# A change to a kernel

A Trainium2 kernel in raw Bass. Each change is traced through the code before it is run; then its result is given, and at the end why.

## The inputs

From the reference program:

~~~python
kernel_name = 'mk_xattn_ffn_d2_seqx_r8_f33ca8'
~~~

The reference program's inputs, by name, type and shape:

~~~text
x: float32 [4, 512, 128]
ctx_768: float32 [4, 77, 96]
mask_BxS_bf1: bool [4, 512]
mask_BxS2_bf1: bool [4, 77]
L0_xattn_Wq: float32 [128, 128]
L0_xattn_bq: float32 [128]
L0_xattn_Wk: float32 [96, 128]
L0_xattn_bk: float32 [128]
L0_xattn_Wv: float32 [96, 128]
L0_xattn_bv: float32 [128]
L0_xattn_Wo: float32 [128, 128]
L0_xattn_bo: float32 [128]
L0_ffn_Wr: float32 [128, 8]
L0_ffn_br: float32 [8]
L0_ffn_W1: float32 [8, 128, 512]
L0_ffn_b1: float32 [8, 512]
L0_ffn_W2: float32 [8, 512, 128]
L0_ffn_b2: float32 [8, 128]
L1_xattn_Wq: float32 [128, 128]
L1_xattn_Wk: float32 [96, 128]
L1_xattn_Wv: float32 [96, 128]
L1_xattn_W_film_in: float32 [128, 256]
L1_xattn_b_film_in: float32 [256]
L1_xattn_W_film_out: float32 [128, 256]
L1_xattn_b_film_out: float32 [256]
L1_xattn_g_norm_in: float32 [128]
L1_xattn_b_norm_in: float32 [128]
L1_xattn_g_norm_out: float32 [128]
L1_xattn_b_norm_out: float32 [128]
L1_xattn_g_ffn: float32 [128]
L1_xattn_b_ffn: float32 [128]
L1_xattn_W1: float32 [128, 512]
L1_xattn_b1: float32 [512]
L1_xattn_W2: float32 [512, 128]
L1_xattn_b2: float32 [128]
L1_xattn_log_dt: float32 [128]
L1_xattn_A_re: float32 [128, 64]
L1_xattn_A_im: float32 [128, 64]
L1_xattn_C_re: float32 [128, 64]
L1_xattn_C_im: float32 [128, 64]
L1_xattn_D_skip: float32 [128]
L1_xattn_mod_gate: float32 []
L1_ffn_rhs: float32 [128, 128]
~~~

## The kernel

This version passes the check below. Parts that the changes do not touch are left out, as marked.

~~~python
from contextlib import ExitStack
import numpy as np
import concourse.bass as bass
from concourse import mybir
ALU = mybir.AluOpType
ACT = mybir.ActivationFunctionType
AX = mybir.AxisListType.X
F32 = mybir.dt.float32
BF16 = mybir.dt.bfloat16
U8 = mybir.dt.uint8
P = 128
B, S, D = 4, 512, 128
T = S // P
NK, DK = 77, 96
H0, HD0 = 16, 8
HG = H0 // 2
GROWS = HG * HD0 + HG
VSTEP = GROWS + HD0
VWIDE = HG * VSTEP + GROWS // 4
HP = H0 // 2
H1, HD1 = 4, 32
PIECES = 6
QROWS = PIECES * HD0
MROWS = 2
SROWS = QROWS + MROWS
E8, HC = 8, 4
HID = HC * P
TOPR = 4
NS = 64
CA, CC = 16, 32
DH = 32
ND = D // DH
NB = 2
EPS = 1e-5
SCALE0 = float(HD0) ** -0.5
SCALE1 = 1.0 / float(np.sqrt(np.float32(HD1)))
PICKED = -(2.0 ** 127)
SENTINEL = 2.0 ** 127
MASKED = -1e30
ROUND = 12582912.0
TWO_PI, PI_ = 6.283185, 3.1415925
QMAX = 127.0
W_COLS = [("wq", 128), ("wo", 128), ("wr", 8), ("bq", 1), ("bk", 1), ("bv", 1), ("b1", E8 * HC)]
V_COLS = [("wq1", 128), ("w1f", HID), ("w2f", HID), ("b1f", HC), ("gf", 1), ("bf", 1)]
G_COLS = [("wfi", 256), ("wfo", 256), ("rhsT", 128), ("are", 128), ("aim", 128), ("cre", 128), ("cim", 128)]
C_COLS = [("ident", 128), ("spread", HG * HD0), ("sign", 1), ("cosoff", 1), ("sinoff", 1), ("p1sign", 1), ("cvec", CC), ("avec", CA)]
R_COLS = [("br", E8), ("b2f", D), ("go", D), ("bout", D), ("gate", 1)]
R2_COLS = [("bo", D), ("gi", D), ("bi", D), ("bfi", 2 * D), ("bfo", 2 * D), ("logdt", D), ("dskip", D)]
X_COLS = [("ctxT", B * NK), ("wk", 128), ("wv", 128), ("wk1", 128), ("wv1", 128)]
def offsets(cols):
    at, out = 0, {}
    for name, width in cols:
        out[name] = (at, at + width)
        at += width
    return out, at
def setup_steps():
    return [("setup_k", 0, 0), ("setup_v", 0, 0)]
def kernel_steps():
    out = [("setup_film", 0, b) for b in range(B)] + [("setup_rhs", 0, 0), ("kgen_base", 0, 0)]
    for dh in range(ND):
        out += [("kgen_tables", 0, dh), ("kgen_mm", 0, dh)]
    return out + [("kgen_dft", 0, 0), ("kgen_spec", 0, 0)]
# ... lines 63 to 79 left out
def moe_steps(b):
    out = []
    for e in range(E8 + 1):
        for c in range(HC):
            if e < E8:
                out.append(("moe_up", b, (e, c)))
            if e >= 1:
                out.append(("moe_down", b, (e - 1, c)))
    return out
# ... lines 89 to 101 left out
def tail_steps(b):
    out = [("dft", b, 0), ("spectrum", b, 0), ("idft", b, 0), ("s4_out", b, 0), ("ln_stats", b, "ffn"),
            ("ln_apply", b, "ffn"), ("norm_T", b, "ffn"), ("ffn_up", b, 0), ("ffn_down", b, 0),
            ("ln_stats", b, "out"), ("ln_apply", b, "out"), ("ln_stats", b, "quant"), ("ln_apply", b, "quant"),
            ("quant", b, 0), ("quant_T", b, 0), ("quant_mm", b, 0)]
    return out
ORDER = """
# ... lines 109 to 117 left out
    kind, b, i = step
# ... lines 119 to 161 left out
def streams():
    return {
        "H": setup_steps() + [s for b in range(B) for s in head_steps(b)],
        "O": [s for b in range(B) for s in tail_steps(b)],
        "T": [s for b in range(B) for s in text_steps(b)],
        "K": kernel_steps(),
        "E": [s for b in range(B) for s in moe_steps(b)],
    }
# ... lines 170 to 174 left out
        for _ in range(int(run[1:] or 1)):
# ... lines 176 to 180 left out
    assert all(next(steps, None) is None for steps in left.values())
    return out
FILLS = {"setup_k": 2, "setup_v": 4, "setup_film": 1, "setup_rhs": 2, "norm_T": 1, "q_proj": 1, "smax": 3, "smax_T": 1,
         "score": 1, "attn_norm": 1, "o_proj": 1, "router": 1, "w_T": 1, "b2_add": 1, "text_q": 1, "topk": 1, "am_T": 1, "film": 1,
         "dft": 2, "idft": 1, "ffn_up": HC, "ffn_down": 1, "quant_T": 1, "quant_mm": 1, "kgen_mm": 1, "kgen_dft": 2}
SIDE = 4
NPT = 2
def place_fills(order):
    count, held, at, where = [0] * SIDE, set(), 0, {}
    def take(key):
        nonlocal at
        while at % SIDE in held:
            at += 1
        bank = at % SIDE
        where[key] = (bank, count[bank])
        count[bank] += 1
        at += 1
        return bank
    for kind, b, i in order:
# ... lines 200 to 210 left out
G_DVE = (["ra0", "ra1", "ra2", "rf", "rf2", "rs", "ar", "ai", "u", "uk", "r", "u32a", "u32k", "u32", "a32", "om", "om2",
# ... lines 212 to 215 left out
G_POOL = (["f1", "f2", "f3", "f4", "b1", "b2", "b3", "b4", "b5", "b6", "m1", "m2"]
          + [(n, i) for i in range(ND) for n in ("m1", "m2", "t1", "t2", "t3", "t4", "tab")] + ["skip"])
GD = {name: n + 1 for n, name in enumerate(G_DVE)}
GP = {name: n + 1 for n, name in enumerate(G_POOL)}
def GA(i, n):
    return 4 + 5 * i + n
LN_KINDS = ["attn", "moe", "text", "ffn", "out", "quant"]
def recurrent_layers(nc, x, w1, w2, wpack, vpack, cpack, rpack, gpack, r2pack, xpack, dftf, dfti, b2, tmask, vmask, out):
    order = plan()
    FILL = place_fills(order)
# ... lines 226 to 232 left out
    with ExitStack() as ctx:
        def sb(name, shape, dt=F32):
            return ctx.enter_context(nc.sbuf_tensor(name, shape, dt))
        def sem(name):
            return ctx.enter_context(nc.semaphore(name))
        AREA = 11680
        area = sb("area", [P, AREA])
        taken = {"first": 0, "later": 0}
        def view(use, shape, dt=F32):
            n = int(np.prod(shape[1:]))
            words = n if dt == F32 else (n + 1) // 2
            a = taken[use]
            taken[use] += words
            assert taken[use] <= AREA, (use, taken)
            v = area[0:shape[0], a:a + words]
            if dt != F32:
                v = v.bitcast(dt)[:, 0:n]
            names = "abcd"[:len(shape) - 1]
            if len(names) > 1:
                v = v.rearrange("p (" + " ".join(names) + ") -> p " + " ".join(names),
                                **{k: m for k, m in zip(names, shape[1:])})
            return v
        W = sb("W", [P, WN])
        V = sb("V", [P, VN])
        C = sb("C", [P, CN])
        R = sb("R", [P, RN])
        W1 = sb("W1", [P, E8, HID])
        W2 = sb("W2", [P, E8, HC, D])
        FW = sb("FW", [P, 2, 4 * P])
        FI = sb("FI", [P, 4, 2 * P])
# ... lines 263 to 265 left out
        G = view("first", [P, GN])
        R2 = view("first", [P, R2N])
        def wc(name):
            return W[:, wcol[name][0]:wcol[name][1]]
        def vc(name):
            return V[:, vcol[name][0]:vcol[name][1]]
        def cc(name):
            return C[:, ccol[name][0]:ccol[name][1]]
        def rc(name):
            return R[:, rcol[name][0]:rcol[name][1]]
        def gc(name):
            return G[:, gcol[name][0]:gcol[name][1]]
        def r2c(name):
            return R2[:, r2col[name][0]:r2col[name][1]]
        def xc(name):
            return XC[:, xcol[name][0]:xcol[name][1]]
        X = sb("X", [P, B, T, D])
        st = {k: sb("st_" + k, [P, T, 6]) for k in LN_KINDS}
        mv = {k: sb("mv_" + k, [P, T, 2]) for k in LN_KINDS}
        ve = {k: sb("ve_" + k, [P, T]) for k in LN_KINDS}
        rstd = {k: sb("rstd_" + k, [P, T]) for k in LN_KINDS}
        xn_head, xn_tail = sb("xn_head", [P, T, D]), sb("xn_tail", [P, T, D])
        xnorm = {"attn": xn_head, "moe": xn_head, "ffn": xn_tail,
                 "out": sb("xn_out", [P, T, D]), "quant": xn_tail}
# ... lines 290 to 293 left out
        KM = sb("KM", [P, 2, HP, B * NK], BF16)
        KA = sb("KA", [P, HP, B * NK], BF16)
        VS = sb("VS", [NK, B, D])
        VP = sb("VP", [P, 2, VWIDE])
        bo2 = sb("bo2", [P, D])
        bqs = sb("bqs", [P, 1])
        qs = sb("qs", [P, S])
        qr = sb("qr", [P, S])
        Q3 = sb("Q3", [P, 3, S], BF16)
        QA = sb("QA", [P, HP, S], BF16)
        mx = sb("mx", [P, T, H0])
        m2 = sb("M2", [P, MROWS, S], BF16)
        M2 = m2[0:H0]
        ZR = [m2.rearrange("p a s -> p (a s)").bitcast(F32), xnT["attn"]]
        PT = sb("PT", [P, NPT, S])
        OV = qs
        OT = qr
        R14 = sb("R14", [P, T, 14])
        RM = sb("RM", [P, T, 8])
        RR = sb("RR", [P, T, 14])
        RD = sb("RD", [P, T, E8])
        RE = sb("RE", [P, T, E8])
        RS = sb("RS", [P, T, E8])
        RZ = sb("RZ", [P, T])
        RZi = sb("RZi", [P, T])
        RW = sb("RW", [P, 2, T, E8])
        RWT = xnT["attn"][0:E8, :]
        HT = sb("HT", [P, 2, HC, S])
        KB = sb("KB", [P, B, H1, NK])
        VT = sb("VT", [P, B * NK])
        FF = sb("FF", [NK + 1, B, 4 * D])
        ones1 = sb("ones1", [1, P], BF16)
        VMb = sb("VMb", [1, B * NK], BF16)
        TM = sb("TM", [P, B * T])
        rvar = sb("rvar", [P, 5, T])
        xn4 = view("later", [P, T, D])
        QT = view("later", [P, S])
        TOP = sb("TOP", [P, 2, H1, TOPR, 8])
        TW = view("later", [P, H1, NK])
        TE = view("later", [P, 2, H1, NK])
        TZ = sb("TZ", [P, 2, 3, H1])
        AM = sb("AM", [P, 2, NK + 1])
        AMT = sb("AMT", [NK + 1, 2, P])
        FAB = view("later", [P, 2, 2 * D])
        FCD = view("later", [P, 2, T, 2 * D])
        XM = view("later", [P, T, D])
        XR = view("later", [P, 2, NB, D])
        XI = view("later", [P, 2, NB, D])
        YR = view("later", [P, 2, NB, D])
        YI = view("later", [P, 2, NB, D])
        KR = sb("KR", [P, 2, NB, D])
        KI = sb("KI", [P, 2, NB, D])
        KD = sb("KD", [P, 2, NB, D])
        Y2 = view("later", [P, T, D])
        GL = view("later", [P, HC, S])
# ... lines 349 to 362 left out
        FO = sb("FO", [P, T, D])
# ... lines 364 to 367 left out
        KT = view("first", [P, T, D])
        before = taken["first"]
# ... lines 370 to 377 left out
        XC = view("first", [DK, XN_])
# ... lines 379 to 383 left out
        FB = view("first", [1, 4 * D])
# ... lines 385 to 389 left out
        moe_h = [ctx.enter_context(nc.psum_tensor(f"moe_h{i}", [P, 512], F32)) for i in range(2)]
        moe_y = [ctx.enter_context(nc.psum_tensor(f"moe_y{i}", [P, 512], F32)) for i in range(2)]
        side = [ctx.enter_context(nc.psum_tensor(f"side{i}", [P, 512], F32)) for i in range(SIDE)]
# ... lines 393 to 409 left out
        ln_out = {k: sem("ln_out_" + k) for k in LN_KINDS}
        text_r = sem("text_r")
        q_hi, q_res, q_mid, q_low, q_spread = (sem(n) for n in ("q_hi", "q_res", "q_mid", "q_low", "q_spread"))
        m_hi, m_spread = sem("m_hi"), sem("m_spread")
        pv_done, rz_ready, xb_ready = sem("pv_done"), sem("rz_ready"), sem("xb_ready")
        pt_zero = sem("pt_zero")
        r_sc, r_max, r_rep, r_diff, r_exp, r_sel, r_sum, r_inv, r_w = (sem(n) for n in (
            "r_sc", "r_max", "r_rep", "r_diff", "r_exp", "r_sel", "r_sum", "r_inv", "r_w"))
        moe_h_full, moe_h_ready, moe_y_full, moe_y_read = (sem(n) for n in (
            "moe_h_full", "moe_h_ready", "moe_y_full", "moe_y_read"))
        top_max, top_rep, top_diff, top_exp, top_sel, top_z, top_zi, top_w, top_acc = (sem(n) for n in (
            "top_max", "top_rep", "top_diff", "top_exp", "top_sel", "top_z", "top_zi", "top_w", "top_acc"))
        film_mul, xm_ready = sem("film_mul"), sem("xm_ready")
        y_a, yc_a = sem("y_a"), sem("yc_a")
        s4_a, s4_ready = sem("s4_a"), sem("s4_ready")
        x3b_ready = sem("x3b_ready")
        out_a, x5_ready = sem("out_a"), sem("x5_ready")
        q_amax, q_scale, q_inv, q_shift, q_int = (sem(n) for n in ("q_amax", "q_scale", "q_inv", "q_shift", "q_int"))
        out_ready, out_stored = sem("out_ready"), sem("out_stored")
        g_dve, g_act, g_pool = sem("g_dve"), sem("g_act"), sem("g_pool")
        ident = cc("ident")
        def bank(kind, b, i, n=0):
            return side[FILL[(kind, b, i, n)][0]]
        def free_for(pe, kind, b, i, n=0):
            k, m = FILL[(kind, b, i, n)]
            if m > 0:
                pe.wait_ge(side_read[k], m)
            return side[k], side_full[k]
        def filled(eng, kind, b, i, n=0):
            k, m = FILL[(kind, b, i, n)]
            eng.wait_ge(side_full[k], m + 1)
            return side[k], side_read[k]
        def emptied(eng, kind, b, i, n=0):
            k, m = FILL[(kind, b, i, n)]
            eng.wait_ge(side_read[k], m + 1)
        def setup_used(eng):
            eng.wait_ge(k_spread, 16 * 2 * PIECES)
            eng.wait_ge(film_brow, 16 * B)
            for b in range(B):
                emptied(eng, "setup_film", 0, b)
            for n in range(2):
                emptied(eng, "setup_rhs", 0, 0, n)
        def normed(kind, b):
            return xn_text[:, b % 2] if kind == "text" else xnorm[kind][:]
        def pv_used(eng, b, h):
            if h % HG == HG - 1:
                k, m = FILL[("pv", b, 0, h // HG)]
                eng.wait_ge(side_full[k], m + 1)
            else:
                eng.wait_ge(pv_done, b * (H0 - 2) + h + 1 - h // HG)
# ... lines 460 to 521 left out
        def _(pe):
            def transpose4(kind, b, i, src, ready, width=P):
                dst, full = free_for(pe, kind, b, i)
                ready()
                for t in range(T):
                    mm = pe.transpose(dst[0:width, t * P:(t + 1) * P], src(t), ident)
                mm.then_inc(full, 1)
            for kind, b, i in order:
# ... lines 530 to 580 left out
                    def maxima_ready():
                        for t in range(T):
                            for n in range(3):
                                emptied(pe, "smax", b, t, n)
# ... lines 585 to 674 left out
                              start=False, stop=True).then_inc(full, 1)
                if kind == "am_T":
                    dst, full = free_for(pe, kind, b, i)
                    pe.wait_ge(top_acc, H1 * (b * T + i + 1))
                    pe.transpose(dst[0:NK + 1, 0:P], AM[:, i % 2, :], ident).then_inc(full, 1)
                if kind == "film":
                    dst, full = free_for(pe, kind, b, i)
# ... lines 682 to 748 left out
        def _(act):
            for kind, b, i in order:
# ... lines 751 to 801 left out
                if kind == "smax_T":
                    src, _ = filled(act, kind, b, i)
                    if b >= 1:
                        act.wait_ge(m_spread, 16 * 2 * MROWS * b)
                    act.activation(M2[:, 0, :], src[0:H0, :], ACT.Copy).then_inc(m_hi, 1)
                if kind == "score":
                    src, read = filled(act, kind, b, i)
                    n = b * H0 + i
                    if i >= NPT:
                        pv_used(act, b, i - NPT)
                    elif b >= 1:
                        pv_used(act, b - 1, H0 - NPT + i)
                    elif i == 0:
                        act.wait_ge(pt_zero, 1)
                    act.activation(PT[0:NK, i % NPT, :], src[0:NK, :], ACT.Exp).then_inc(read, 1)
                if kind == "attn_sum":
                    src, read = filled(act, "pv", b, 0, i)
                    act.wait_ge(rz_ready, 2 * b + i + 1)
                    act.activation(OV[64 * i:64 * i + 64, :], src[0:64, :], ACT.Copy).then_inc(read, 1)
                if kind == "route_exp":
                    act.wait_ge(r_diff, b + 1)
                    act.activation(RE[:], RD[:], ACT.Exp).then_inc(r_exp, 1)
                if kind == "w_T":
                    src, read = filled(act, kind, b, i)
                    act.activation(RWT[:], src[0:E8, :], ACT.Copy).then_inc(read, 1)
                if kind == "moe_up":
                    e, c = i
# ... lines 829 to 833 left out
                    act.activation(HT[:, m % 2, c, :], moe_h[n % 2][:], ACT.Relu,
                                   bias=wc("b1")[:, e * HC + c:e * HC + c + 1]).then_inc(moe_h_ready, 1)
                if kind == "text_q":
                    src, read = filled(act, kind, b, i)
                    act.activation(QT[:], src[:], ACT.Copy, scale=SCALE1).then_inc(read, 1)
                if kind == "topk" and i[1] == 0:
                    n = b * T + i[0]
                    act.wait_ge(top_diff, n + 1)
                    act.activation(TE[:, n % 2], TE[:, n % 2], ACT.Exp).then_inc(top_exp, 1)
                if kind == "am_T":
                    src, read = filled(act, kind, b, i)
                    act.activation(AMT[:, i % 2, :], src[0:NK + 1, 0:P], ACT.Copy).then_inc(read, 1)
                if kind == "film":
                    src, read = filled(act, kind, b, i)
                    n = b * T + i
                    if n >= 2:
                        act.wait_ge(xm_ready, n - 1)
                    act.activation(FAB[:, i % 2, :], src[:, 0:2 * D], ACT.Copy).then_inc(fab_ready, 1)
                    if b >= 2 and i == 0:
                        act.wait_ge(s4_a, b - 1)
# ... lines 854 to 888 left out
        def _(dve):
# ... lines 890 to 893 left out
            dve.memset(minus_half[:], -0.5).then_inc(const_ready, 1)
            dve.memset(AM[:, :, NK:NK + 1], 1.0).then_inc(const_ready, 1)
            dve.memset(ones1[:], 1.0).then_inc(const_ready, 1)
            dve.memset(KA[32:64], 1.0).then_inc(ones_ready, 1)
            dve.memset(KA[96:128], 1.0).then_inc(ones_ready, 1)
            dve.memset(PT[64:P], 0.0).then_inc(pt_zero, 1)
            def replaced(b, t, r, h):
                if r == 0 and h == H1 - 1:
                    emptied(dve, "topk", b, t)
                else:
                    dve.wait_ge(top_rep, (b * T + t) * (TOPR * H1 - 1) + r * H1 + h + (r == 0))
            def gelem(name, ins):
                ins.then_inc(g_dve, 1)
                dve.wait_ge(g_dve, GD[name])
            for kind, b, i in order:
                if kind == "setup_k":
                    dve.wait_ge(w_in, 16)
                    dve.tensor_copy(bvb[:], wc("bv").broadcast_to((P, P))).then_inc(v_bias, 1)
                    dve.wait_ge(k_pieces, 1)
                    dve.tensor_tensor(kr[:], kf[:], K3[:, 0, :], ALU.subtract).then_inc(k_ready, 1)
# ... lines 914 to 934 left out
                if kind == "ln_stats":
# ... lines 936 to 956 left out
                    dve.wait_ge(ln_mv[i], b + 1)
                    dve.tensor_scalar(ve[i][:], mv[i][:, :, 1], EPS, None, ALU.add).then_inc(ln_ve[i], 1)
                if kind == "ln_apply":
                    src = {"attn": X[:, b], "moe": X[:, b], "text": X[:, b], "ffn": X3b[:], "out": X4[:],
                           "quant": xnorm["out"][:]}[i]
                    dve.wait_ge(ln_rstd[i], b + 1)
                    for t in range(T):
                        ins = dve.tensor_scalar(normed(i, b)[:, t, :], src[:, t, :], mv[i][:, t, 0:1], rstd[i][:, t:t + 1],
                                                ALU.subtract, ALU.mult)
                    ins.then_inc(ln_out[i], 1)
                    if i == "out":
                        dve.wait_ge(ln_out["out"], b + 1)
                        y = xnorm["out"][:]
                        dve.tensor_tensor(y, y, rc("go").unsqueeze(1).broadcast_to((P, T, D)), ALU.mult).then_inc(out_a, 1)
                        dve.wait_ge(out_a, 2 * b + 1)
                        dve.tensor_tensor(y, y, rc("bout").unsqueeze(1).broadcast_to((P, T, D)), ALU.add).then_inc(out_a, 1)
                        dve.wait_ge(out_a, 2 * b + 2)
                        dve.tensor_tensor(y, y, X[:, b], ALU.add).then_inc(x5_ready, 1)
                    if i == "text":
                        dve.wait_ge(text_r, 5 * (b + 1))
                        for t in range(T):
                            ins = dve.tensor_scalar(xn4[:, t, :], src[:, t, :], mv[i][:, t, 0:1], rvar[:, 4, t:t + 1],
                                                    ALU.subtract, ALU.mult)
                        ins.then_inc(ln_out[i], 1)
                if kind == "smax":
                    for n in range(3):
                        src, read = filled(dve, kind, b, i, n)
                        heads = min(6, H0 - 6 * n)
                        dve.tensor_reduce(mx[:, i, 6 * n:6 * n + heads], src[:, 0:heads * NK].rearrange("p (h k) -> p h k", k=NK),
                                          AX, ALU.max, negate=True).then_inc(read, 1)
                if kind == "smax_T":
                    src, read = filled(dve, kind, b, i)
                    dve.wait_ge(m_hi, b + 1)
                    dve.tensor_tensor(M2[:, 1, :], src[0:H0, :], M2[:, 0, :], ALU.subtract).then_inc(read, 1)
                if kind == "attn_sum":
                    src, _ = filled(dve, "pv", b, 0, i)
                    if b >= 1:
                        emptied(dve, "attn_norm", b - 1, 0)
                    dve.reciprocal(ZR[i][64:GROWS, :], src[64:GROWS, :]).then_inc(rz_ready, 1)
                if kind == "attn_norm":
                    src, read = filled(dve, kind, b, i)
                    emptied(dve, "pv", b, 0, 0)
                    emptied(dve, "pv", b, 0, 1)
                    dve.tensor_tensor(OT[:], src[:], OV[:], ALU.mult).then_inc(read, 1)
                if kind == "o_proj":
                    src, read = filled(dve, kind, b, i)
                    dve.wait_ge(xb_ready, b + 1)
                    dve.tensor_tensor(X[:, b].rearrange("p t d -> p (t d)"), src[:], X[:, b].rearrange("p t d -> p (t d)"),
                                      ALU.add).then_inc(read, 1)
# ... lines 1006 to 1047 left out
                if kind == "topk":
                    t, r = i
                    n = b * T + t
                    a = n % 2
                    if r == 0:
                        src, read = filled(dve, kind, b, t)
                    for h in range(H1):
                        s = src[:, h * NK:(h + 1) * NK] if r == 0 else TW[:, h, :]
                        if r > 0:
                            replaced(b, t, r - 1, h)
                        dve.max(TOP[:, a, h, r, :], s).then_inc(top_max, 1)
                    if r == 0:
                        dve.wait_ge(top_max, (n * TOPR + 1) * H1)
                        dve.tensor_tensor(TE[:, a], src[:, 0:H1 * NK].rearrange("p (h k) -> p h k", h=H1),
                                          TOP[:, a, :, 0, 0:1].broadcast_to((P, H1, NK)), ALU.subtract)\
                           .then_inc(top_diff, 1)
                    for h in range(H1):
                        s = src[:, h * NK:(h + 1) * NK] if r == 0 else TW[:, h, :]
                        if r > 0:
                            dve.wait_ge(top_max, (n * TOPR + r) * H1 + h + 1)
                        dve.match_replace(TW[:, h, :], TOP[:, a, h, r, :], s, PICKED)\
                           .then_inc(read if r == 0 and h == H1 - 1 else top_rep, 1)
                if kind == "topw":
                    n = b * T + i
                    a = n % 2
                    replaced(b, i, TOPR - 1, H1 - 1)
                    dve.wait_ge(top_exp, n + 1)
                    dve.scalar_tensor_tensor(TE[:, a], TW[:], PICKED, TE[:, a], ALU.is_equal, ALU.mult).then_inc(top_sel, 1)
                    dve.wait_ge(top_sel, n + 1)
                    dve.tensor_reduce(TZ[:, a, 0, :], TE[:, a], AX, ALU.add).then_inc(top_z, 1)
                    dve.wait_ge(top_z, n + 1)
                    dve.reciprocal(TZ[:, a, 1, :], TZ[:, a, 0, :]).then_inc(top_zi, 1)
                    dve.wait_ge(top_zi, n + 1)
                    if n == 0:
                        dve.wait_ge(tm_ready, 1)
                    dve.tensor_scalar(TZ[:, a, 2, :], TZ[:, a, 1, :], TM[:, n:n + 1], 1.0 / H1, ALU.mult, ALU.mult)\
                       .then_inc(top_w, 1)
                    dve.wait_ge(top_w, n + 1)
                    if n >= 2:
                        k, m = FILL[("am_T", (n - 2) // T, (n - 2) % T, 0)]
                        dve.wait_ge(side_full[k], m + 1)
                    for h in range(H1):
                        if h == 0:
                            dve.tensor_scalar(AM[:, a, 0:NK], TE[:, a, h, :], TZ[:, a, 2, h:h + 1], None, ALU.mult)\
                               .then_inc(top_acc, 1)
                        else:
                            dve.wait_ge(top_acc, n * H1 + h)
                            dve.scalar_tensor_tensor(AM[:, a, 0:NK], TE[:, a, h, :], TZ[:, a, 2, h:h + 1], AM[:, a, 0:NK],
                                                     ALU.mult, ALU.add).then_inc(top_acc, 1)
                if kind == "spectrum":
                    emptied(dve, "dft", b, 0, 0)
                    emptied(dve, "dft", b, 0, 1)
                    if b == 0:
                        dve.wait_ge(g_dve, GD["spec"])
                    def bc(k, c, dist):
                        return k[:, c, dist:dist + 1, :].broadcast_to((P, NB, D))
# ... lines 1104 to 1132 left out
                    dve.tensor_tensor(X3b[:], X3b[:], normed("text", b), ALU.add).then_inc(s4_ready, 1)
# ... lines 1134 to 1155 left out
                if kind == "quant_mm":
# ... lines 1157 to 1162 left out
                        ins = dve.scalar_tensor_tensor(FO[:, t, :], src[:, t * P:(t + 1) * P], qa[:, 1, t:t + 1],
                                                       rbc[:], ALU.mult, ALU.mult)
                    ins.then_inc(read, 1)
                    emptied(dve, kind, b, i)
                    dve.tensor_tensor(FO[:], FO[:], xnorm["out"][:], ALU.add).then_inc(out_ready, 1)
                if kind == "setup_rhs":
                    dve.wait_ge(v_in, 32)
                    emptied(dve, "setup_v", 0, 0, 3)
# ... lines 1171 to 1254 left out
        def _(pool):
            def gelem(name, ins):
                ins.then_inc(g_pool, 1)
                pool.wait_ge(g_pool, GP[name])
# ... lines 1259 to 1264 left out
            for kind, b, i in order:
# ... lines 1266 to 1281 left out
                if kind == "v_place":
# ... lines 1283 to 1286 left out
                        pv_used(pool, b - 1, H0 - 1)
                    for g in range(2):
                        v = VP[:, g, 0:HG * VSTEP].rearrange("p (h w) -> p h w", w=VSTEP)
                        ins = pool.tensor_copy(v[0:NK, :, 0:HD0],
                                               VS[:, b, 64 * g:64 * g + 64].rearrange("p (h d) -> p h d", h=HG))
                    ins.then_inc(v_placed, 1)
                if kind == "attn_norm":
                    if b == 0:
                        emptied(pool, "setup_v", 0, 0, 2)
                    pool.wait_ge(ln_out["attn"], b + 1)
                    pool.tensor_tensor(X[:, b], X[:, b], bo2[:].unsqueeze(1).broadcast_to((P, T, D)), ALU.add)\
                        .then_inc(xb_ready, 1)
                if kind == "film":
                    n = b * T + i
                    pool.wait_ge(fab_ready, n + 1)
                    pool.wait_ge(ln_out["text"], 2 * (b + 1))
                    if b >= 1 and i == 0:
                        for q in range(2):
                            emptied(pool, "dft", b - 1, 0, q)
                    pool.tensor_tensor(XM[:, i, :], xn4[:, i, :], FAB[:, i % 2, 0:D], ALU.mult).then_inc(film_mul, 1)
                    pool.wait_ge(film_mul, n + 1)
                    pool.tensor_tensor(XM[:, i, :], XM[:, i, :], FAB[:, i % 2, D:2 * D], ALU.add).then_inc(xm_ready, 1)
                if kind == "spectrum":
                    emptied(pool, "dft", b, 0, 0)
                    emptied(pool, "dft", b, 0, 1)
                    if b == 0:
                        pool.wait_ge(g_dve, GD["spec"])
                    def bc(k, c, dist):
                        return k[:, c, dist:dist + 1, :].broadcast_to((P, NB, D))
# ... lines 1316 to 1324 left out
                if kind == "ffn_up":
                    pool.wait_ge(s4_ready, b + 1)
                    pool.wait_ge(ln_out["ffn"], b + 1)
                    pool.tensor_tensor(X3b[:], X3b[:], rc("b2f").unsqueeze(1).broadcast_to((P, T, D)), ALU.add)\
                        .then_inc(x3b_ready, 1)
                if kind == "setup_film" and i == 0:
                    pool.wait_ge(v_in, 32)
                    pool.wait_ge(r_in, 32)
                    gate = rc("gate")
# ... lines 1334 to 1383 left out
def kernel(**inputs):
# ... lines 1385 to 1387 left out
    def col(v):
        return v.reshape(-1, P).T
    def twice(m):
        return np.concatenate([m.T, m.T], 0)
    def parity(m):
        return m.reshape(-1, HP, 2, HD0).transpose(0, 2, 3, 1).reshape(-1, D)
# ... lines 1394 to 1408 left out
    L = 4 * P
# ... lines 1410 to 1422 left out
    cpack = np.concatenate([np.eye(P), spread, np.where(p % 2, -1.0, 1.0)[:, None], np.where(top, 0.25, 0.0)[:, None],
                            np.where(top, 0.0, 0.25)[:, None], np.where(top, 2.0, -2.0)[:, None],
                            np.tile(np.arange(CC), (P, 1)), np.tile(np.arange(CA), (P, 1))], 1).astype(np.float32)
    ins = {"x": a["x"], "w1": a["L0_ffn_W1"], "w2": a["L0_ffn_W2"], "wpack": wpack, "vpack": vpack, "cpack": cpack,
           "rpack": rpack, "gpack": gpack, "r2pack": r2pack, "xpack": xpack, "dftf": dftf, "dfti": dfti,
           "b2": a["L0_ffn_b2"], "tmask": a["mask_BxS_bf1"].view(np.uint8).reshape(B * T, P).T,
           "vmask": a["mask_BxS2_bf1"].view(np.uint8).reshape(1, B * NK)}
    nc = bacc.Bacc("TRN2", target_bir_lowering=False, num_devices=1)
    arrays, args = {}, []
    for name, v in ins.items():
        v = np.ascontiguousarray(v)
        arrays["in_" + name] = v
        args.append(nc.dram_tensor("in_" + name, v.shape, mybir.dt.from_np(v.dtype), kind="ExternalInput").ap())
    args.append(nc.dram_tensor("out_dram", (B, S, D), F32, kind="ExternalOutput").ap())
# ... lines 1437 to 1440 left out
~~~

## The check

Each version is built for the chip and then run in the instruction-level simulator with its race detector on. The run must end, and the outputs must be finite and agree with the reference within bounds. A version can fail by a data race, a semaphore race, a deadlock, NaN or inf, wrong values, a read of memory that it has not written, or a refusal by the build. The simulator fills memory that was never written with NaN and refuses most reads of bytes that still belong to an earlier tile.

## Change 1, to the kernel above

~~~diff
--- before.py
+++ after.py
@@ -294,7 +294,7 @@
         KM = sb("KM", [P, 2, HP, B * NK], BF16)
         KA = sb("KA", [P, HP, B * NK], BF16)
         VS = sb("VS", [NK, B, D])
-        VP = sb("VP", [P, 2, VWIDE])
+        VP = sb("VP", [NK, 2, VWIDE])
         bo2 = sb("bo2", [P, D])
         bqs = sb("bqs", [P, 1])
         qs = sb("qs", [P, S])
@@ -305,7 +305,7 @@
         m2 = sb("M2", [P, MROWS, S], BF16)
         M2 = m2[0:H0]
         ZR = [m2.rearrange("p a s -> p (a s)").bitcast(F32), xnT["attn"]]
-        PT = sb("PT", [P, NPT, S])
+        PT = sb("PT", [NK, NPT, S])
         OV = qs
         OT = qr
         R14 = sb("R14", [P, T, 14])
@@ -332,6 +332,7 @@
         TW = view("later", [P, H1, NK])
         TE = view("later", [P, 2, H1, NK])
         TZ = sb("TZ", [P, 2, 3, H1])
+        NM = sb("NM", [P, 2, H1])
         AM = sb("AM", [P, 2, NK + 1])
         AMT = sb("AMT", [NK + 1, 2, P])
         FAB = view("later", [P, 2, 2 * D])
@@ -411,19 +412,18 @@
         text_r = sem("text_r")
         q_hi, q_res, q_mid, q_low, q_spread = (sem(n) for n in ("q_hi", "q_res", "q_mid", "q_low", "q_spread"))
         m_hi, m_spread = sem("m_hi"), sem("m_spread")
-        pv_done, rz_ready, xb_ready = sem("pv_done"), sem("rz_ready"), sem("xb_ready")
-        pt_zero = sem("pt_zero")
+        pv_done, rz_ready, zi_ready, xb_ready = sem("pv_done"), sem("rz_ready"), sem("zi_ready"), sem("xb_ready")
         r_sc, r_max, r_rep, r_diff, r_exp, r_sel, r_sum, r_inv, r_w = (sem(n) for n in (
             "r_sc", "r_max", "r_rep", "r_diff", "r_exp", "r_sel", "r_sum", "r_inv", "r_w"))
         moe_h_full, moe_h_ready, moe_y_full, moe_y_read = (sem(n) for n in (
             "moe_h_full", "moe_h_ready", "moe_y_full", "moe_y_read"))
-        top_max, top_rep, top_diff, top_exp, top_sel, top_z, top_zi, top_w, top_acc = (sem(n) for n in (
-            "top_max", "top_rep", "top_diff", "top_exp", "top_sel", "top_z", "top_zi", "top_w", "top_acc"))
+        top_max, top_rep, top_neg, top_sel, top_z, top_zi, top_w, top_mul, top_acc = (sem(n) for n in (
+            "top_max", "top_rep", "top_neg", "top_sel", "top_z", "top_zi", "top_w", "top_mul", "top_acc"))
         film_mul, xm_ready = sem("film_mul"), sem("xm_ready")
         y_a, yc_a = sem("y_a"), sem("yc_a")
         s4_a, s4_ready = sem("s4_a"), sem("s4_ready")
         x3b_ready = sem("x3b_ready")
-        out_a, x5_ready = sem("out_a"), sem("x5_ready")
+        xo_ready, x5_ready = sem("xo_ready"), sem("x5_ready")
         q_amax, q_scale, q_inv, q_shift, q_int = (sem(n) for n in ("q_amax", "q_scale", "q_inv", "q_shift", "q_int"))
         out_ready, out_stored = sem("out_ready"), sem("out_stored")
         g_dve, g_act, g_pool = sem("g_dve"), sem("g_act"), sem("g_pool")
@@ -675,7 +675,7 @@
                               start=False, stop=True).then_inc(full, 1)
                 if kind == "am_T":
                     dst, full = free_for(pe, kind, b, i)
-                    pe.wait_ge(top_acc, H1 * (b * T + i + 1))
+                    pe.wait_ge(top_acc, b * T + i + 1)
                     pe.transpose(dst[0:NK + 1, 0:P], AM[:, i % 2, :], ident).then_inc(full, 1)
                 if kind == "film":
                     dst, full = free_for(pe, kind, b, i)
@@ -811,12 +811,12 @@
                         pv_used(act, b, i - NPT)
                     elif b >= 1:
                         pv_used(act, b - 1, H0 - NPT + i)
-                    elif i == 0:
-                        act.wait_ge(pt_zero, 1)
-                    act.activation(PT[0:NK, i % NPT, :], src[0:NK, :], ACT.Exp).then_inc(read, 1)
+                    act.activation(PT[:, i % NPT, :], src[0:NK, :], ACT.Exp).then_inc(read, 1)
                 if kind == "attn_sum":
                     src, read = filled(act, "pv", b, 0, i)
-                    act.wait_ge(rz_ready, 2 * b + i + 1)
+                    if b >= 1:
+                        emptied(act, "attn_norm", b - 1, 0)
+                    act.activation(ZR[i][64:GROWS, :], src[64:GROWS, :], ACT.Copy).then_inc(rz_ready, 1)
                     act.activation(OV[64 * i:64 * i + 64, :], src[0:64, :], ACT.Copy).then_inc(read, 1)
                 if kind == "route_exp":
                     act.wait_ge(r_diff, b + 1)
@@ -838,8 +838,16 @@
                     act.activation(QT[:], src[:], ACT.Copy, scale=SCALE1).then_inc(read, 1)
                 if kind == "topk" and i[1] == 0:
                     n = b * T + i[0]
-                    act.wait_ge(top_diff, n + 1)
-                    act.activation(TE[:, n % 2], TE[:, n % 2], ACT.Exp).then_inc(top_exp, 1)
+                    a = n % 2
+                    src, read = filled(act, kind, b, i[0])
+                    act.wait_ge(top_neg, n + 1)
+                    if n >= 2:
+                        act.wait_ge(top_acc, n - 1)
+                    for h in range(H1):
+                        if h == H1 - 1:
+                            act.wait_ge(top_rep, (n * TOPR + 1) * H1)
+                        ins = act.activation(TE[:, a, h, :], src[:, h * NK:(h + 1) * NK], ACT.Exp, bias=NM[:, a, h:h + 1])
+                    ins.then_inc(read, 1)
                 if kind == "am_T":
                     src, read = filled(act, kind, b, i)
                     act.activation(AMT[:, i % 2, :], src[0:NK + 1, 0:P], ACT.Copy).then_inc(read, 1)
@@ -896,12 +904,8 @@
             dve.memset(ones1[:], 1.0).then_inc(const_ready, 1)
             dve.memset(KA[32:64], 1.0).then_inc(ones_ready, 1)
             dve.memset(KA[96:128], 1.0).then_inc(ones_ready, 1)
-            dve.memset(PT[64:P], 0.0).then_inc(pt_zero, 1)
             def replaced(b, t, r, h):
-                if r == 0 and h == H1 - 1:
-                    emptied(dve, "topk", b, t)
-                else:
-                    dve.wait_ge(top_rep, (b * T + t) * (TOPR * H1 - 1) + r * H1 + h + (r == 0))
+                dve.wait_ge(top_rep, ((b * T + t) * TOPR + r) * H1 + h + 1)
             def gelem(name, ins):
                 ins.then_inc(g_dve, 1)
                 dve.wait_ge(g_dve, GD[name])
@@ -960,18 +964,25 @@
                     src = {"attn": X[:, b], "moe": X[:, b], "text": X[:, b], "ffn": X3b[:], "out": X4[:],
                            "quant": xnorm["out"][:]}[i]
                     dve.wait_ge(ln_rstd[i], b + 1)
-                    for t in range(T):
-                        ins = dve.tensor_scalar(normed(i, b)[:, t, :], src[:, t, :], mv[i][:, t, 0:1], rstd[i][:, t:t + 1],
-                                                ALU.subtract, ALU.mult)
-                    ins.then_inc(ln_out[i], 1)
                     if i == "out":
-                        dve.wait_ge(ln_out["out"], b + 1)
-                        y = xnorm["out"][:]
-                        dve.tensor_tensor(y, y, rc("go").unsqueeze(1).broadcast_to((P, T, D)), ALU.mult).then_inc(out_a, 1)
-                        dve.wait_ge(out_a, 2 * b + 1)
-                        dve.tensor_tensor(y, y, rc("bout").unsqueeze(1).broadcast_to((P, T, D)), ALU.add).then_inc(out_a, 1)
-                        dve.wait_ge(out_a, 2 * b + 2)
-                        dve.tensor_tensor(y, y, X[:, b], ALU.add).then_inc(x5_ready, 1)
+                        if b >= 1:
+                            dve.wait_ge(out_ready, b)
+                        y = xnorm["out"]
+                        for t in range(T):
+                            ins = dve.scalar_tensor_tensor(y[:, t, :], src[:, t, :], mv[i][:, t, 0:1], rc("go"),
+                                                           ALU.subtract, ALU.mult)
+                        ins.then_inc(ln_out[i], 1)
+                        dve.wait_ge(ln_out[i], b + 1)
+                        dve.wait_ge(xo_ready, b + 1)
+                        for t in range(T):
+                            ins = dve.scalar_tensor_tensor(y[:, t, :], y[:, t, :], rstd[i][:, t:t + 1], X[:, b, t, :],
+                                                           ALU.mult, ALU.add)
+                        ins.then_inc(x5_ready, 1)
+                    else:
+                        for t in range(T):
+                            ins = dve.tensor_scalar(normed(i, b)[:, t, :], src[:, t, :], mv[i][:, t, 0:1], rstd[i][:, t:t + 1],
+                                                    ALU.subtract, ALU.mult)
+                        ins.then_inc(ln_out[i], 1)
                     if i == "text":
                         dve.wait_ge(text_r, 5 * (b + 1))
                         for t in range(T):
@@ -988,16 +999,13 @@
                     src, read = filled(dve, kind, b, i)
                     dve.wait_ge(m_hi, b + 1)
                     dve.tensor_tensor(M2[:, 1, :], src[0:H0, :], M2[:, 0, :], ALU.subtract).then_inc(read, 1)
-                if kind == "attn_sum":
-                    src, _ = filled(dve, "pv", b, 0, i)
-                    if b >= 1:
-                        emptied(dve, "attn_norm", b - 1, 0)
-                    dve.reciprocal(ZR[i][64:GROWS, :], src[64:GROWS, :]).then_inc(rz_ready, 1)
                 if kind == "attn_norm":
                     src, read = filled(dve, kind, b, i)
                     emptied(dve, "pv", b, 0, 0)
                     emptied(dve, "pv", b, 0, 1)
-                    dve.tensor_tensor(OT[:], src[:], OV[:], ALU.mult).then_inc(read, 1)
+                    dve.reciprocal(OT[:], src[:]).then_inc(zi_ready, 1)
+                    dve.wait_ge(zi_ready, b + 1)
+                    dve.tensor_tensor(OT[:], OT[:], OV[:], ALU.mult).then_inc(read, 1)
                 if kind == "o_proj":
                     src, read = filled(dve, kind, b, i)
                     dve.wait_ge(xb_ready, b + 1)
@@ -1050,28 +1058,21 @@
                     n = b * T + t
                     a = n % 2
                     if r == 0:
-                        src, read = filled(dve, kind, b, t)
+                        src, _ = filled(dve, kind, b, t)
                     for h in range(H1):
                         s = src[:, h * NK:(h + 1) * NK] if r == 0 else TW[:, h, :]
                         if r > 0:
                             replaced(b, t, r - 1, h)
                         dve.max(TOP[:, a, h, r, :], s).then_inc(top_max, 1)
-                    if r == 0:
-                        dve.wait_ge(top_max, (n * TOPR + 1) * H1)
-                        dve.tensor_tensor(TE[:, a], src[:, 0:H1 * NK].rearrange("p (h k) -> p h k", h=H1),
-                                          TOP[:, a, :, 0, 0:1].broadcast_to((P, H1, NK)), ALU.subtract)\
-                           .then_inc(top_diff, 1)
                     for h in range(H1):
                         s = src[:, h * NK:(h + 1) * NK] if r == 0 else TW[:, h, :]
-                        if r > 0:
-                            dve.wait_ge(top_max, (n * TOPR + r) * H1 + h + 1)
-                        dve.match_replace(TW[:, h, :], TOP[:, a, h, r, :], s, PICKED)\
-                           .then_inc(read if r == 0 and h == H1 - 1 else top_rep, 1)
+                        dve.wait_ge(top_max, (n * TOPR + r) * H1 + h + 1)
+                        dve.match_replace(TW[:, h, :], TOP[:, a, h, r, :], s, PICKED).then_inc(top_rep, 1)
                 if kind == "topw":
                     n = b * T + i
                     a = n % 2
                     replaced(b, i, TOPR - 1, H1 - 1)
-                    dve.wait_ge(top_exp, n + 1)
+                    emptied(dve, "topk", b, i)
                     dve.scalar_tensor_tensor(TE[:, a], TW[:], PICKED, TE[:, a], ALU.is_equal, ALU.mult).then_inc(top_sel, 1)
                     dve.wait_ge(top_sel, n + 1)
                     dve.tensor_reduce(TZ[:, a, 0, :], TE[:, a], AX, ALU.add).then_inc(top_z, 1)
@@ -1086,14 +1087,10 @@
                     if n >= 2:
                         k, m = FILL[("am_T", (n - 2) // T, (n - 2) % T, 0)]
                         dve.wait_ge(side_full[k], m + 1)
-                    for h in range(H1):
-                        if h == 0:
-                            dve.tensor_scalar(AM[:, a, 0:NK], TE[:, a, h, :], TZ[:, a, 2, h:h + 1], None, ALU.mult)\
-                               .then_inc(top_acc, 1)
-                        else:
-                            dve.wait_ge(top_acc, n * H1 + h)
-                            dve.scalar_tensor_tensor(AM[:, a, 0:NK], TE[:, a, h, :], TZ[:, a, 2, h:h + 1], AM[:, a, 0:NK],
-                                                     ALU.mult, ALU.add).then_inc(top_acc, 1)
+                    dve.tensor_tensor(TE[:, a], TE[:, a], TZ[:, a, 2, :].unsqueeze(2).broadcast_to((P, H1, NK)), ALU.mult)\
+                       .then_inc(top_mul, 1)
+                    dve.wait_ge(top_mul, n + 1)
+                    dve.tensor_reduce(AM[:, a, 0:NK], TE[:, a].rearrange("p h k -> p k h"), AX, ALU.add).then_inc(top_acc, 1)
                 if kind == "spectrum":
                     emptied(dve, "dft", b, 0, 0)
                     emptied(dve, "dft", b, 0, 1)
@@ -1163,8 +1160,9 @@
                         ins = dve.scalar_tensor_tensor(FO[:, t, :], src[:, t * P:(t + 1) * P], qa[:, 1, t:t + 1],
                                                        rbc[:], ALU.mult, ALU.mult)
                     ins.then_inc(read, 1)
-                    emptied(dve, kind, b, i)
-                    dve.tensor_tensor(FO[:], FO[:], xnorm["out"][:], ALU.add).then_inc(out_ready, 1)
+                    if b == B - 1:
+                        emptied(dve, kind, b, i)
+                        dve.tensor_tensor(FO[:], FO[:], xnorm["out"][:], ALU.add).then_inc(out_ready, 1)
                 if kind == "setup_rhs":
                     dve.wait_ge(v_in, 32)
                     emptied(dve, "setup_v", 0, 0, 3)
@@ -1287,7 +1285,7 @@
                         pv_used(pool, b - 1, H0 - 1)
                     for g in range(2):
                         v = VP[:, g, 0:HG * VSTEP].rearrange("p (h w) -> p h w", w=VSTEP)
-                        ins = pool.tensor_copy(v[0:NK, :, 0:HD0],
+                        ins = pool.tensor_copy(v[:, :, 0:HD0],
                                                VS[:, b, 64 * g:64 * g + 64].rearrange("p (h d) -> p h d", h=HG))
                     ins.then_inc(v_placed, 1)
                 if kind == "attn_norm":
@@ -1296,6 +1294,13 @@
                     pool.wait_ge(ln_out["attn"], b + 1)
                     pool.tensor_tensor(X[:, b], X[:, b], bo2[:].unsqueeze(1).broadcast_to((P, T, D)), ALU.add)\
                         .then_inc(xb_ready, 1)
+                if kind == "topk" and i[1] == 0:
+                    n = b * T + i[0]
+                    a = n % 2
+                    pool.wait_ge(top_max, (n * TOPR + 1) * H1)
+                    if n >= 2:
+                        emptied(pool, "topk", (n - 2) // T, (n - 2) % T)
+                    pool.tensor_scalar(NM[:, a, :], TOP[:, a, :, 0, 0], -1.0, None, ALU.mult).then_inc(top_neg, 1)
                 if kind == "film":
                     n = b * T + i
                     pool.wait_ge(fab_ready, n + 1)
@@ -1306,6 +1311,10 @@
                     pool.tensor_tensor(XM[:, i, :], xn4[:, i, :], FAB[:, i % 2, 0:D], ALU.mult).then_inc(film_mul, 1)
                     pool.wait_ge(film_mul, n + 1)
                     pool.tensor_tensor(XM[:, i, :], XM[:, i, :], FAB[:, i % 2, D:2 * D], ALU.add).then_inc(xm_ready, 1)
+                if kind == "dft":
+                    pool.wait_ge(ln_out["text"], 2 * (b + 1))
+                    pool.tensor_tensor(X[:, b], X[:, b], rc("bout").unsqueeze(1).broadcast_to((P, T, D)), ALU.add)\
+                        .then_inc(xo_ready, 1)
                 if kind == "spectrum":
                     emptied(pool, "dft", b, 0, 0)
                     emptied(pool, "dft", b, 0, 1)
@@ -1327,6 +1336,9 @@
                     pool.wait_ge(ln_out["ffn"], b + 1)
                     pool.tensor_tensor(X3b[:], X3b[:], rc("b2f").unsqueeze(1).broadcast_to((P, T, D)), ALU.add)\
                         .then_inc(x3b_ready, 1)
+                if kind == "quant_mm" and b < B - 1:
+                    emptied(pool, kind, b, i)
+                    pool.tensor_tensor(FO[:], FO[:], xnorm["out"][:], ALU.add).then_inc(out_ready, 1)
                 if kind == "setup_film" and i == 0:
                     pool.wait_ge(v_in, 32)
                     pool.wait_ge(r_in, 32)
~~~

### Trace

1. The hunks in order.
- `VP`, `PT`: 128 partitions become `NK` = 77.
- New SBUF tensor `NM` [P, 2, H1].
- Semaphores: `pt_zero`, `top_diff`, `top_exp`, `out_a` go; `zi_ready`, `top_neg`, `top_mul`, `xo_ready` come.
- PE `am_T`: `top_acc` threshold becomes n + 1.
- ACT `score`: `pt_zero` wait goes. ACT `attn_sum`: copies the sums into `ZR[i]`, increments `rz_ready`.
- ACT `topk`: four Exp read the PSUM bank `src` with bias `NM`, write `TE`, increment `read`.
- DVE: `PT` memset goes; `replaced` counts 16 per token tile.
- DVE `ln_apply` "out": two loops over `y`; waits on `out_ready`, `xo_ready`.
- DVE `attn_sum` goes; the reciprocal moves to `attn_norm`, into `OT`.
- DVE `topk`: subtract goes; every `match_replace` waits on `top_max`, increments `top_rep`.
- DVE `topw`: `emptied` replaces `top_exp`; multiply, then reduce into `AM`.
- DVE `quant_mm`: final add only for b = 3.
- Pool: `v[:, ...]`; new `NM` write; `bout` add into `X[:, b]`; final add for b < 3.

2. Shapes. ACT writes `PT[:, i % NPT, :]` from `src[0:NK, :]`, 77 partitions each side. Pool copies `VS` (77 partitions) into `v[:, :, 0:HD0]`, now also 77. The pv matmul and the initialisation of `VP` are left out. The Exp covers all 77 rows of each slot, so the memset has nothing left to cover.

3. `attn_sum`. Do two engines share the pv bank? Both reads are now on ACT, and `read` sits on the second. The DVE block took away the wait `emptied(dve, "attn_norm", b - 1, 0)`; ACT carries it over. `rz_ready` still rises twice per batch: 2 after b = 0, 8 after b = 3. `ZR[0]` aliases `m2`, but on partitions 64 to 71 against `M2` on 0 to 15. In `attn_norm` the reciprocal writes `OT`, `zi_ready >= b + 1` orders the multiply behind it, and the multiply releases the bank. The earlier readers of `OT` (alias `qr`) are left out; the first write stands behind the same three waits as before.

4. `top_rep` counts. Each tile n now gives 4 × 4 = 16 increments. `replaced(b, t, r, h)` waits for 16n + 4r + h + 1: n = 0, r = 0, h = 0 gives 1; n = 5, r = 3, h = 3 gives 96; n = 15 gives 256. These match the `match_replace` of that round and head. The `top_max` wait has the same form and matches too.

5. The `topk` bank, n = 0, r = 0. DVE issues four `dve.max` on `src[:, h * NK:(h + 1) * NK]`, bringing `top_max` to 4. Four `match_replace` follow, whose input `s` for r = 0 is again the PSUM slice; they bring `top_rep` to 1, 2, 3, 4. Pool waits `top_max >= (n * TOPR + 1) * H1` = 4, writes `NM[:, 0, :]`, and increments `top_neg` to 1.

6. ACT for n = 0 waits on `filled` and `top_neg >= 1`. It then issues Exp for h = 0, 1, 2 on columns 0:77, 77:154, 154:231 of `src`. The wait `act.wait_ge(top_rep, (n * TOPR + 1) * H1)` = 4 stands under `if h == H1 - 1`, so only h = 3 has it. Is anything else holding h = 0 to 2 behind the DVE reads of the bank? The chain to them is `top_max >= 4` → Pool → `top_neg`. It covers the four `max`, and the four `match_replace` come after those. In the other direction, each `match_replace` waits only on `top_max`, which DVE itself increments. No printed wait relates the three Exp to the four `match_replace`.

7. Does that count, both being reads? `src` is one `side` tensor, [P, 512] F32, 2 KiB per partition, one bank; both engines read all 128 partitions, so all four quadrants. The Trainium skill, PSUM — Partial Sum Buffer, states that any two engines on one bank and quadrant at once raise a collision error, a ScalarE read against a VectorE read included, and also at disjoint columns; readers then get wrong data. The version before kept readers apart: DVE alone read this bank, and in `attn_sum` ACT waited on `rz_ready` before its read. Here both streams are released by the same event, `top_max` reaching 4. For n = 7 the event is 116 and only h = 3 waits `top_rep >= 116`; for n = 15 it is 244. The unordered pair exists on all sixteen tiles: a bank conflict.

8. Release of the bank. `read` is on the h = 3 Exp, which follows `top_rep >= 16n + 4`, so the next PE fill comes after both readers. One increment per fill remains, so `side_read` counts hold.

9. `NM`, `TE`, `TOP` reuse. `NM[:, a]` is written before `top_neg`; for n = 2 Pool waits `emptied` of tile 0, ACT's last read of slot 0. ACT overwrites `TE[:, 0]` at n = 2 after `top_acc >= 1`, the reduce of tile 0. `topw` reads `TE` after `emptied(dve, "topk", b, i)`. `TOP[:, a]` is rewritten at n + 2; Pool's read precedes `top_neg`, ACT's `read`, and DVE's `emptied` in `topw` of n, provided the order puts that `topw` first, which `text_steps` decides out of sight. Pool touches only SBUF, and the bias is a [P, 1] slice.

10. `AM`. `top_mul >= n + 1` orders the reduce after the multiply. `top_acc` rises once per tile, and PE waits n + 1: 1 at the first tile, 16 at the last. The sum over h of `TE` times `TZ[:, a, 2, h]` is the old value.

11. `ln_apply` "out". The result is ((x − mean)·go)·rstd + (X + bout), equal to the old expression. `ln_out >= b + 1` separates the loops, `xo_ready >= b + 1` orders Pool's add before the read of `X`, and `out_ready >= b` guards `y` against Pool's read for b − 1. Pool's write of `X[:, b]` waits `ln_out["text"] >= 2(b + 1)`, the last printed reader. Whether left-out lines read `X[:, b]` later is not shown.

12. `quant_mm`. `out_ready` gets one increment per batch, from Pool for b = 0, 1, 2 and from DVE for b = 3. Can the two be confused? DVE's increment follows its own `out_ready >= 3` wait in `ln_apply` "out", so the count is ordered. The guard on rewriting `FO` is in left-out lines.

13. Weighing. The one fault in the printed lines is that of steps 5 to 7: ACT's Exp for h = 0 to 2 and DVE's round-0 `match_replace` read one PSUM bank with no order between them, from tile 0 on. The lack of order holds on every schedule. The remaining doubt is whether the timing overlaps and whether the detector flags read against read. The other counts close. The forecast is a data race by PSUM bank conflict in `topk`.

Verdict before the run: it fails with a data race (chance of passing: 27 in 100).

### Result

The version failed with a data race.

~~~text
PsumBankConflict: PSUM bank conflict (core 0): Activation READ(side0) and the earlier DVE READ(side0) both use PSUM bank 4, partitions 0-31, and nothing orders them: the earlier instruction is DVE instruction #316 and engine Activation is only synchronized with DVE instructions through #312.
Prior Instruction I-3954 : DVE MatchReplace wait:S[top_max]>=4 out=[dt.float32@area_set+2791:[[11680, 128], [1, 77]]] in=[dt.float32@TOP_set+96:[[256, 128], [1, 8]], dt.float32@side0_set+231:[[512, 128], [1, 77]]] imm_value=-1.7014118346046923e+38  update:S[top_rep]++1
Current Instruction I-2762 : ACT Activation wait:S[top_neg]>=1 out=[dt.float32@area_set+2868:[[11680, 128], [1, 77]]] in=[dt.float32@side0_set:[[512, 128], [1, 77]], dt.float32@NM_set:[[8, 128], [1, 1]], 1, 0] func=ActivationFunctionType.Exp 
~~~

## Trying a fix

Step 6 found it. DVE #316 is the h = 3 `match_replace` of tile 0 (column 231, `top_max` >= 4); the ACT instruction is the h = 0 Exp, synchronised only through #312, the fourth `max`. All four Exp need `top_rep` >= 16n + 4, since the whole bank counts.

~~~diff
--- before.py
+++ after.py
@@ -844,7 +844,6 @@
                     if n >= 2:
                         act.wait_ge(top_acc, n - 1)
+                    act.wait_ge(top_rep, (n * TOPR + 1) * H1)
                     for h in range(H1):
-                        if h == H1 - 1:
-                            act.wait_ge(top_rep, (n * TOPR + 1) * H1)
                         ins = act.activation(TE[:, a, h, :], src[:, h * NK:(h + 1) * NK], ACT.Exp, bias=NM[:, a, h:h + 1])
                     ins.then_inc(read, 1)
~~~

All four Exp now stand behind the last round-0 `match_replace`, so neither engine reads the bank beside the other. The threshold, 4 for n = 0 and 244 for n = 15, is unchanged. Those `match_replace` wait only on `top_max`, so no circular wait arises from moving it. The release stays on the h = 3 Exp. What remains is a second fault that the first hid, in the readers of `X`, `FO` or `ZR` in left-out lines. Chance of passing: 82 in 100.

The patched version passed the check.

The run confirms that ordering all four Exp behind round 0's `match_replace` clears the report; the patched version was not run on a chip. The patch cures the fault and adds no needless order: it gives up only the overlap that was the conflict. The forecast's "What remains is a second fault" is false as worded: none showed, and its place in left-out lines was a guess. The printed lines show no other place to mend.

## Why change 1 failed

The rule comes from the message and from the Trainium skill, PSUM — Partial Sum Buffer, which agree: two engines must not access one bank and quadrant at once, reads against reads and disjoint columns included. Before the change, ACT's Exp read `TE` in SBUF, so among the printed lines only DVE read the `topk` fill. On a chip, an overlap in time would raise a collision error and give wrong reads by that page (not run).

The trace in hindsight. Steps 6 and 7 decided it, by the real cause. One phrase in step 7 is false: "both streams are released by the same event, `top_max` reaching 4". The `match_replace` thresholds at n = 0, round 0 are 1, 2, 3, 4, so only h = 3 and Pool wait for 4. The values 96, 116, 244 and 256 recount correctly.

The result settles step 13's doubt: the detector flags read against read, on missing order. Steps 2, 3, 9, 11 and 12 rested partly on left-out lines. The patched version keeps that code and passed, so the check objects to none of it. The trace named no second fault, and none showed.

To carry over. When a change gives a PSUM bank a second engine, check that every one of its accesses, not just the one that releases the bank, is ordered against all of the other engine's accesses to the same 32-partition quadrants of that bank. Disjoint columns and read-only access do not exempt the pair.
